# Transformer block: layer norm, shared-KV attention, output projection, second norm, FFN

A Trainium2 kernel in raw Bass for eight cores, and a series of changes to it. Each change is traced through the code, then its result is given.

Each core handles 2048 query rows against 4096 keys; the attention runs as 84 segments of key chunks, one slot per chunk in `CHUNKS`, for 8 head pairs. In a slot the tensor engine forms scores in `sps`, the scalar engine exponentiates them into `ptu`, and `pv_half` matmuls accumulate into `osum`, which lies in the PSUM tensor `obk`. Some chunks, the `OFF` tiles, are exponentiated by the DVE with a polynomial into `peb` and added to `osum` by `pv_off`. Most projections, transposes, `OFF` scores and FFN steps form one list, `USES`, which a tensor and a vector generator walk in the same order through two side banks, counted by `smd` and `sev`. `pace` runs both generators dry when the kernel is built and fixes how many of their items go into each slot; hand-written semaphores order all engines at run time.

## The inputs

The reference program's inputs, by name, type and shape, before any split over the cores:

~~~text
L0_attn_x: float32 [4, 4096, 1024]
L0_attn_query_proj: float32 [16, 64, 1024]
L0_attn_key_proj: float32 [1024, 64]
L0_attn_value_proj: float32 [1024, 64]
L0_attn_output_proj: float32 [1024, 16, 64]
L0_ffn_Win: float32 [1024, 64]
L0_ffn_bin_: float32 [64]
L0_ffn_W1: float32 [64, 16]
L0_ffn_b1: float32 [64, 16]
L0_ffn_W2: float32 [64, 16]
L0_ffn_b2: float32 [64]
L0_ffn_Wout: float32 [64, 1024]
L0_ffn_bout: float32 [1024]
~~~

## The kernel

This version passes the check below. Parts that the changes do not touch are left out, as marked.

~~~python
import contextlib
import math
import numpy as np
import ml_dtypes
import concourse.bass as bass
import concourse.mybir as mybir
from concourse.bass_utils import run_bass_kernel_spmd
from concourse.alu_op_type import AluOpType as ALU
F32 = mybir.dt.float32
BF16 = mybir.dt.bfloat16
AF = mybir.ActivationFunctionType
D = 1024
DCH = 8
NOWN = 2048
NFULL = 4096
NHP = 8
NK = 4
NTW = 512
NTILES = 32
NSLAB = 8
OTILES = 16
EPS = 1e-5
NPT = 8
SEGS = [(0, hp, 4 * sl, 4 * sl + 4) for sl in range(2) for hp in range(4)]
SEGS += [(0, hp, 0, 8) for hp in range(4, NHP)]
SEGS += [(0, hp, 4 * sl, 4 * sl + 4) for sl in range(2, NSLAB) for hp in range(NHP)]
SEGS += [(k, hp, 0, 32) for k in range(1, NK) for hp in range(NHP)]
OFF = {1: [(8, 20), (24, 28)], 2: [(8, 20), (24, 28)], 3: [(8, 26)]}
OFFS = [[] if k == 0 else OFF[k] for k, _, _, _ in SEGS]
CHUNKS = [[c for c in range(a, b) if c not in dict(OFFS[s])] for s, (_, _, a, b) in enumerate(SEGS)]
OFF_TILES = [(s, o) for s in range(len(SEGS)) for o in range(len(OFFS[s]))]
OFF_NO = {t: j for j, t in enumerate(OFF_TILES)}
SEG_AT = [0]
for _c in CHUNKS:
    SEG_AT.append(SEG_AT[-1] + len(_c))
NG = SEG_AT[-1]
SEG_OF = [s for s in range(len(SEGS)) for _ in CHUNKS[s]]
NE = 4
SCORE_SCALE = 0.125 * math.log2(math.e) * 2.0 ** 23
POLY = (2.0441215200, 2.6636315355, -2.2010429926, 14.1465820490)
POLY_SHIFT = 6
POLY_SCALE = (1 + POLY[0] + POLY[1]) * (1 + POLY[2] + POLY[3])
LAST = NK - 1
GROUPS = [[4 * b + t for t in range(4)] for b in range(LAST)] + [[12, 13], [14, 15]]
GROUP_OF = {t: gi for gi, ts in enumerate(GROUPS) for t in ts}
def last_part(s):
    return SEGS[s][3] == 32
def queries_of(s):
    k, i, a, b = SEGS[s]
    return [("Q", k, c) for c in ([i] if k < LAST else [2 * (i % 4), 2 * (i % 4) + 1])]
def pv_at(s, r):
    d = 1 if SEGS[s][0] == 0 else 2
    if r < d:
        return []
    if r < 3 * d:
        return list(range(3 * (r - d), 3 * (r - d) + 3))
    return [2 * r, 2 * r + 1]
def phase_a_order():
    def slab(s):
        return [("tr", i, 0) for i in range(4 * s, 4 * s + 4)] + [("K", s, 0)]
    def q(k, *chunks):
        return [("Q", k, c) for c in chunks]
    tr = slab(1)
    o = [("V", 0, 0)] + q(0, 1) + tr[:1] + q(0, 2) + tr[1:2] + q(0, 3) + tr[2:3] + q(0, 4) + tr[3:]
    o += [("V", 1, 0)] + q(0, 5, 6, 7)
    for s in range(2, NSLAB):
        o += slab(s) + [("V", s, 0)]
    return o + q(1, *range(NHP))
def output_parts(b):
    op = [[("op", 4 * b + t, h) for h in range(2)] for t in range(4)]
    fo = [("fo", 4 * b + t, h) for t in range(4) for h in range(2)]
    return op + [[], [("s2", b, 0)], fo[0:4], fo[4:8]]
def later_order():
    o = []
    for p in range(24):
        k, i = 1 + p // NHP, p % NHP
        if i == 0:
            parts = output_parts(k - 1)
        seg = len(SEGS) - 24 + p
        o += [("E", OFF_NO[seg, j], h) for j in range(p > 0, len(OFFS[seg])) for h in range(2)]
        o += [("Q", k + 1, i)] if k < LAST else []
        if k < LAST:
            o += parts[i]
        elif i < 4:
            o += parts[2 * i] + parts[2 * i + 1]
        else:
            o += [[("op", 12, 0), ("op", 12, 1), ("op", 13, 0), ("op", 13, 1)],
                  [("s2", 3, 0)],
                  [("fo", t, h) for t in (12, 13) for h in range(2)],
                  [("oq", t, h) for t in (14, 15) for h in range(2)]][i - 4]
        o += [("E", OFF_NO[seg + 1, 0], h) for h in range(2)] if p < 23 and OFFS[seg + 1] else []
    return o + [("ot", LAST, NHP - 1)]
USES = phase_a_order() + later_order()
USE_NO = {u: n for n, u in enumerate(USES)}
def slab_buf(s):
    return s if s < 4 else 4 if s % 2 == 0 else 0
def heads_moved(n):
    k = 8 * LAST
    return 16 * (n // 2 + 1) if n < k else 16 * (k // 2) + 32 * ((n - k) // 2 + 1)
class Dry:
    def wait_ge(self, *a, **k):
        return self
    then_inc = matmul = transpose = tensor_copy = tensor_scalar = tensor_tensor = wait_ge
    scalar_tensor_tensor = bn_stats = bn_aggr = wait_ge
SLOT = 92
SCORES = 22
SWITCH = 20
HALF = 12
PIECE = 22
PE_LAG = 25
TR_LAG = 6
def pace(pe_side, dve_side):
    at = {}
    moves = []
    now = [-2]
    def note(name, value, later=0):
        at[name, value] = now[0] + later
        if name in ("trd", "otd"):
            moves.append((name, value - 1))
    def ok(need, lag):
        return all(v <= 0 or at.get((name, v), 1 << 30) <= now[0] - lag for name, v in need)
    pe, dve = pe_side(Dry(), note), dve_side(Dry(), note)
    head = {"pe": next(pe), "dve": next(dve)}
    counts = {w: {} for w in ("pe_s", "pe_v", "pe", "dve_s", "dve_v", "dve")}
    def run(which, gen, where):
        counts[where][now[0]] = counts[where].get(now[0], 0) + 1
        head[which] = next(gen, None)
    def force(want, where):
        n = 0
        while not ok(want, -TR_LAG):
            mm = [("smd", v if name == "sev" else USE_NO["E", v - 1, 1] + 1)
                  for name, v in want if v > 0]
            if not ok(mm, 0) and ok(head["pe"], -TR_LAG):
                run("pe", pe, "pe" + where)
                n += 1
            else:
                assert head["dve"] is not None and ok(head["dve"][0], -TR_LAG), (now, head)
                run("dve", dve, "dve" + where)
        return n
    pe_lag = dve_lag = 0
    for g in range(-2, NG + 1):
        now[0] = g
        forced = 0
        if g + 2 < NG:
            s = SEG_OF[g + 2]
            mc = CHUNKS[s][g + 2 - SEG_AT[s]]
            want = [("sev", USE_NO.get(q, -1) + 1) for q in queries_of(s)]
            want.append(("sev", USE_NO.get(("K", mc // 4, 0), -1) + 1))
            if g == -2:
                want.append(("sev", USE_NO["V", 0, 0] + 1))
            forced += force(want, "_s")
        ends = [s for s in range(len(SEGS)) if g == SEG_AT[s + 1]]
        for s in ends:
            if last_part(s):
                note("onr", 8 * SEGS[s][0] + SEGS[s][1] + 1)
                note("otd", 8 * SEGS[s][0] + SEGS[s][1] + 1, TR_LAG)
            dve_lag += 110 if last_part(s) else 75
        if g < 0 or g >= NG:
            continue
        s = SEG_OF[g]
        halves = pv_at(s, g - SEG_AT[s])
        want = [("sev", USE_NO["V", CHUNKS[s][h // 2] // 4, 0] + 1) for h in halves]
        off = [o for o, (_, r) in enumerate(OFFS[s]) if r == g - SEG_AT[s]]
        j = OFF_NO[s, off[0]] + 1 if off else 0
        forced += force(want + [("exv", j)], "_v")
        if off:
            note("epv", j)
        pe_lag = min(pe_lag + PIECE * forced, PE_LAG)
        t = SCORES + HALF * (len(halves) + 2 * len(off)) + (SWITCH if halves or forced else 0)
        switch = 0 if halves or forced else SWITCH
        while head["pe"] is not None and ok(head["pe"], 1):
            if pe_lag + t + switch + PIECE - SLOT > (PE_LAG if g >= 14 else 75):
                break
            run("pe", pe, "pe")
            t += switch + PIECE
            switch = 0
        pe_lag = max(0, pe_lag + t - SLOT)
        room = SLOT + (20 if g + 1 in SEG_AT else 115)
        while head["dve"] is not None and ok(head["dve"][0], 1) and dve_lag + head["dve"][1] <= room:
            dve_lag += head["dve"][1]
            run("dve", dve, "dve")
        dve_lag = max(0, dve_lag - SLOT)
    return counts, moves
def build_nc():
    nc = bass.Bass("TRN2", target_bir_lowering=False)
    x_own = nc.dram_tensor("x_own", [NOWN, D], F32, kind="ExternalInput").ap()
    x_oth = nc.dram_tensor("x_oth", [NOWN, D], F32, kind="ExternalInput").ap()
    wq_d = nc.dram_tensor("wq", [NHP, 128, DCH * 128], F32, kind="ExternalInput").ap()
    wk_d = nc.dram_tensor("wk", [128, DCH * 64], F32, kind="ExternalInput").ap()
    wv_d = nc.dram_tensor("wv", [128, DCH * 64], F32, kind="ExternalInput").ap()
    wp_d = nc.dram_tensor("wp", [128, DCH * D], F32, kind="ExternalInput").ap()
    win_d = nc.dram_tensor("win2", [128, DCH * 128], F32, kind="ExternalInput").ap()
    wout_d = nc.dram_tensor("wout2", [128, D], F32, kind="ExternalInput").ap()
    w1p_d = nc.dram_tensor("w1p", [128, 8], F32, kind="ExternalInput").ap()
    b1p_d = nc.dram_tensor("b1p", [128, 8], F32, kind="ExternalInput").ap()
    w2p_d = nc.dram_tensor("w2p", [128, 8], F32, kind="ExternalInput").ap()
    bin2_d = nc.dram_tensor("bin2", [128, 1], F32, kind="ExternalInput").ap()
    b2h_d = nc.dram_tensor("b2h", [128, 1], F32, kind="ExternalInput").ap()
    bout_d = nc.dram_tensor("boutbc", [128, D], F32, kind="ExternalInput").ap()
    ident_d = nc.dram_tensor("ident", [128, 128], BF16, kind="ExternalInput").ap()
    out_d = nc.dram_tensor("out", [NOWN, D], F32, kind="ExternalOutput").ap()
# ... lines 202 to 204 left out
    def xtile(i):
        return xo_r[i] if i < OTILES else xt_r[i - OTILES]
    st = contextlib.ExitStack()
    with st:
        def sbuf(name, shape, dt):
            return st.enter_context(nc.sbuf_tensor(name, shape, dt))
        def psum(name, shape):
            return st.enter_context(nc.psum_tensor(name, shape, F32))
        def sem(name):
            return st.enter_context(nc.semaphore("sem_" + name))
# ... lines 215 to 238 left out
        qt = sbuf("qt", [128, 2, NHP, NTW], BF16)
        ot = sbuf("ot", [128, 2, NHP, NTW], BF16)
        ptu = sbuf("ptu", [128, NPT, 1024], BF16)
        xbuf = sbuf("xbuf", [128, 4, D], F32)
        r1u = sbuf("r1u", [128, 4, D], BF16)
        oacc = sbuf("oacc", [128, NHP, 2, 260], F32)
        zrec = sbuf("zrec", [128, 2, 2, 4, 1], F32)
        on = sbuf("on", [128, 2, 4, 128], BF16)
        g2b = sbuf("g2b", [128, NTW], BF16)
        s2sb = sbuf("s2sb", [128, NTW], F32)[:, :]
        hz = [sbuf(f"hz{q}", [128, NTW], F32)[:, :] for q in range(2)]
        hr = [sbuf(f"hr{q}", [128, NTW], F32)[:, :] for q in range(2)]
        gacc = [sbuf(f"gacc{q}", [128, NTW], F32)[:, :] for q in range(2)]
        zt = [hz[0][:, 0:256], hz[0][:, 256:512], hz[1][:, 0:256], hz[1][:, 256:512]]
        warm = sbuf("warm", [128, 1], F32)
        lnp = sbuf("lnp", [128, 1], F32)
        r2t = r1t[:, 4]
        peb = r1t[:, 0].rearrange("p c t -> p (c t)").rearrange("p (n x) -> p n x", n=NE)
        etmp = oacc[:, :, :, :].rearrange("p a b c -> p (a b c)")
        ez, em, eu, ew = (etmp[:, 1024 * i:1024 * (i + 1)] for i in range(4))
        ez_i, em_i = ez.bitcast(mybir.dt.int32), em.bitcast(mybir.dt.int32)
        sps = [psum("spa", [128, 1024]), psum("spb", [128, 1024])]
        obk = psum("ob", [128, 1024])
        side = [psum("sda", [128, NTW]), psum("sdb", [128, NTW])]
        osum = obk[:, :].rearrange("p (h x) -> p h x", h=2)[:, :, 0:260]
        idl = sem("ident_load")
        small = sem("small_loads")
        xl = [sem(f"xload{q}") for q in range(4)]
        xol = [sem(f"xload_pool{q}") for q in range(4)]
        xtl = [sem(f"xtra_load{q}") for q in range(4)]
        wkl, wvl, wpl, winl, woutl = (sem(n + "_load") for n in ("wk", "wv", "wp", "win", "wout"))
# ... lines 270 to 278 left out
        bns = sem("bn_stats")
        agg = sem("ln_aggr")
        nrm = sem("normed")
        sev = sem("side_evac")
        oev = sem("o_evac")
        rcp = sem("z_recip")
# ... lines 285 to 288 left out
        pol = sem("poly_step")
        exv = sem("exped_by_dve")
        opt = sem("tail_out_proj")
        xad = sem("tail_x_added")
# ... lines 293 to 317 left out
        def wait_x(e, li):
            if 4 <= li < 8:
                e.wait_ge(xtl[li - 4], 16)
            elif li >= NTILES + 4:
                e.wait_ge(xol[li % 4], 16 * ((li - NTILES) // 4))
            else:
                e.wait_ge(xl[li % 4], 16 * (li // 4 + (li < 4)))
        def xt(li):
            return xtra[:, li - 4, :] if 4 <= li < 8 else xbuf[:, li % 4, :]
        def wait_ev(e, n):
            if n >= 0:
                e.wait_ge(sev, n + 1)
        kbank = [sps[1][:, 512:640], obk[:, 0:128]]
        qbank = [obk[:, 512 + 128 * i:640 + 128 * i] for i in range(3)] + [sps[1][:, 0:128]]
        def queries(k, i, hh):
            rows = slice(64 * hh, 64 * hh + 64)
            if k < LAST:
                return qt[rows, k % 2, i, :]
            return qt[rows, k % 2, 2 * (i % 4):2 * (i % 4) + 2, 256 * (i // 4):256 * (i // 4) + 256]
        def pe_side(te, note):
            for n, (kind, a, b) in enumerate(USES):
                bank = side[n % 2]
                free = ("sev", n - 1)
                if kind == "tr":
                    yield [free, ("nrm", a + 1)]
                    wait_ev(te, n - 2)
                    te.wait_ge(nrm, a + 1)
                    view = bank[:, :].bitcast(BF16)
                    for j in range(DCH):
# ... lines 347 to 443 left out
        def pv_half(te, s, h):
            k, hp, a, b = SEGS[s]
            n = len(CHUNKS[s])
            i, hd = h // 2, h % 2
            g = SEG_AT[s] + i
            for c in range(4):
                r = te.matmul(osum[:, hd, c * 65:(c + 1) * 65],
                              ptu[:, g % NPT, hd * 512 + c * 128:hd * 512 + (c + 1) * 128],
                              vab[:, CHUNKS[s][i], :], start=(i == 0 and c == 0), stop=(i == n - 1),
                              skip_group_check=True)
            if h == 2 * n - 1:
                r.then_inc(pvd, 1)
        def pv_off(te, s, o):
            j = OFF_NO[s, o]
            te.wait_ge(exv, j + 1)
            for hd in range(2):
                for c in range(4):
                    r = te.matmul(osum[:, hd, c * 65:(c + 1) * 65],
                                  peb[:, j % NE, hd * 512 + c * 128:hd * 512 + (c + 1) * 128],
                                  vab[:, OFFS[s][o][0], :], start=False, stop=False, skip_group_check=True)
            r.then_inc(epv, 1)
        def ln_stats_a(v, li):
            q = li % 4
            wait_x(v, li)
            v.bn_stats(lnst[:, q, 0:6], xt(li)[:, 0:512])
        def ln_stats_b(v, li):
            q = li % 4
            v.bn_stats(lnst[:, q, 6:12], xt(li)[:, 512:1024]).then_inc(bns, 1)
            v.wait_ge(bns, li + 1)
            v.bn_aggr(lnmv[:, q, :], lnst[:, q, :]).then_inc(agg, 1)
        def ln_stats(v, li):
            ln_stats_a(v, li)
            ln_stats_b(v, li)
        def ln_norm(v, li):
            q = li % 4
            v.wait_ge(rsd, li + 1)
            if 4 <= li < 8:
                v.wait_ge(ptr, li - 3)
            elif li < NTILES + 4:
                if li >= 8:
                    v.wait_ge(smd, USE_NO["tr", li - 4, 0] + 1)
            else:
                v.wait_ge(trl[q], 16 * ((li - NTILES) // 4))
            v.tensor_scalar(r1u[:, q, :], xt(li), lnmv[:, q, 0:1], rstd[:, q, :],
                            op0=ALU.subtract, op1=ALU.mult).then_inc(nrm, 1)
        def dve_side(v, note):
            stats = norms = 4
            late = []
            for n, (kind, a, b) in enumerate(USES):
                ahead = [u[1] for u in USES[n:n + 4] if u[0] == "tr" and n]
                while ahead and stats <= ahead[-1]:
# ... lines 495 to 498 left out
                    stats += 1
                    note("agg", stats)
                ahead = [u[1] for u in USES[n:n + 2] if u[0] == "tr" and n]
                while ahead and norms <= ahead[-1]:
                    yield [("agg", norms + 1)], 82
                    ln_norm(v, norms)
                    norms += 1
                    note("nrm", norms)
                bank = side[n % 2]
                yield [("smd", n + 1), ("onr", 8 if (kind, a) == ("E", 0) else 0)], 42 if kind in ("V", "ot") else 70
                v.wait_ge(smd, n + 1)
                if kind == "E":
                    j = a
                    if b == 0 and j == 0:
                        v.wait_ge(onr, 8)
                    elif b == 0:
                        v.wait_ge(exv, j)
                    v.tensor_scalar(ez_i[:, b * 512:(b + 1) * 512], bank[:], (127 - POLY_SHIFT) * 2.0 ** 23,
                                    0.0, op0=ALU.add, op1=ALU.max).then_inc(sev, 1)
                elif kind == "tr":
                    v.tensor_copy(r1t[:, slab_buf(a // 4), :, (a % 4) * 128:(a % 4 + 1) * 128],
                                  bank[:, :].bitcast(BF16).rearrange("p (j t) -> p j t", t=128)
                                  ).then_inc(sev, 1)
                elif kind == "K":
                    v.tensor_scalar(k2t[:, a * 512:(a + 1) * 512], bank[:], SCORE_SCALE, None,
                                    op0=ALU.mult).then_inc(sev, 1)
                elif kind == "V":
                    v.tensor_copy(vab[:, 4 * a:4 * a + 4, 0:64],
                                  bank[:, 0:256].rearrange("p (m d) -> p m d", d=64)).then_inc(sev, 1)
                elif kind == "Q":
                    v.tensor_copy(qt[:, a % 2, b, :], bank[:]).then_inc(sev, 1)
                elif kind == "ot":
                    i, q0 = b % 4, 256 * (b // 4)
                    v.tensor_copy(ot[:, a % 2, 2 * i:2 * i + 2, q0:q0 + 256],
                                  bank[:, :].bitcast(BF16)[:, 0:512].rearrange("p (c t) -> p c t", c=2)
                                  ).then_inc(sev, 1)
                elif kind in ("op", "oq"):
                    t = a % 4
                    if b == 0:
                        wait_x(v, NTILES + a)
                    xh = xbuf[:, t, b * 512:(b + 1) * 512]
                    v.tensor_tensor(xh, xh, bank[:], op=ALU.add).then_inc(sev, 1)
                elif kind == "s2":
                    w = 128 * len(GROUPS[a])
                    v.tensor_copy(s2sb[:, 0:w], bank[:, 0:w]).then_inc(sev, 1)
                else:
                    t = a % 4
                    xh = xbuf[:, t, b * 512:(b + 1) * 512]
                    v.tensor_tensor(xh, xh, bank[:], op=ALU.add).then_inc(sev, 1)
                    note("sev", n + 1)
                    yield [], 70
                    v.wait_ge(sev, n + 1)
                    if a == 0 and b == 0:
                        v.wait_ge(boutl, 16)
                    v.tensor_tensor(xh, xh, boutbc[:, b * 512:(b + 1) * 512], op=ALU.add).then_inc(bad, 1)
                note("sev", n + 1)
                if kind == "E" and b == 1:
                    yield [], 72
                    v.wait_ge(sev, n + 1)
                    v.tensor_scalar(em_i, ez_i, 0x7FFFFF, 0x3F800000, op0=ALU.bitwise_and,
                                    op1=ALU.bitwise_or).then_inc(pol, 1)
# ... lines 560 to 562 left out
                    v.wait_ge(pol, 5 * j + 1)
                    v.scalar_tensor_tensor(eu, em, POLY[0], em, op0=ALU.add, op1=ALU.mult).then_inc(pol, 1)
                    yield [], 125
                    v.scalar_tensor_tensor(ew, em, POLY[2], em, op0=ALU.add, op1=ALU.mult).then_inc(pol, 1)
                    yield [], 125
                    v.wait_ge(pol, 5 * j + 4)
                    v.scalar_tensor_tensor(ew, ew, POLY[3], ez, op0=ALU.add, op1=ALU.mult).then_inc(pol, 1)
                    yield [("epv", j - NE + 1)], 125
                    v.wait_ge(pol, 5 * j + 5)
                    if j >= NE:
                        v.wait_ge(epv, j - NE + 1)
                    v.scalar_tensor_tensor(peb[:, j % NE, :], eu, POLY[1], ew, op0=ALU.add,
                                           op1=ALU.mult).then_inc(exv, 1)
                    note("exv", j + 1)
                if late:
                    li = late.pop()
                    yield [("agg", li + 1)], 82
                    ln_norm(v, li)
                    note("trd", li + 1, TR_LAG)
                if kind == "op" and b == 1:
                    li = NTILES + a
                    yield [], 70
                    v.wait_ge(sev, n + 1)
                    ln_stats_a(v, li)
                    yield [], 90
                    ln_stats_b(v, li)
                    note("agg", li + 1)
                    if n + 1 < len(USES) and USES[n + 1][0] == "op":
                        late.append(li)
                    else:
                        yield [("agg", li + 1)], 82
                        ln_norm(v, li)
                        note("trd", li + 1, TR_LAG)
                if kind == "s2":
                    f = 16 * a
                    v.wait_ge(sev, n + 1)
                    for p in range(8):
                        yield [], 60
                        z, hh = hz[p % 2][:, 0:w], hr[p % 2][:, 0:w]
                        ga, gb = gacc[p % 2][:, 0:w], gacc[(p + 1) % 2][:, 0:w]
                        v.tensor_scalar(z, s2sb[:, 0:w], w1p[:, p:p + 1], b1adj[:, p:p + 1],
                                        op0=ALU.mult, op1=ALU.add).then_inc(ffn, 1)
                        yield [], 60
                        v.wait_ge(ffn, f + 2 * p + 1)
                        v.tensor_scalar(hh, z, 0.0, w2p[:, p:p + 1], op0=ALU.max,
                                        op1=ALU.mult).then_inc(ffn, 1)
                        if p:
                            yield [], 75
                            v.wait_ge(ffn, f + 2 * p + 2)
                        if p == 1:
                            v.scalar_tensor_tensor(ga, hr[0][:, 0:w], b2h[:], hh, op0=ALU.add,
                                                   op1=ALU.add).then_inc(gac, 1)
                        elif 1 < p < 7:
                            v.wait_ge(gac, 6 * a + p - 1)
                            v.tensor_tensor(ga, gb, hh, op=ALU.add).then_inc(gac, 1)
                        elif p == 7:
                            v.wait_ge(gac, 6 * a + 6)
                            v.tensor_tensor(g2b[:, 0:w], gb, hh, op=ALU.add).then_inc(g2c, 1)
                    note("g2c", a + 1)
        counts, moves = pace(pe_side, dve_side)
        def run(gen, n):
            for _ in range(n):
                next(gen, None)
        block = st.enter_context(nc.Block())
        @block.tensor
        def _(te):
# ... lines 629 to 631 left out
            for step in range(5):
                if step < 4:
                    te.wait_ge(nrm, step + 1)
                    if step >= 2:
                        te.wait_ge(pta, step - 1)
# ... lines 637 to 663 left out
            for g in range(-2, NG):
# ... lines 665 to 668 left out
                if g + 2 < NG:
                    s = SEG_OF[g + 2]
                    k, hp, a, b = SEGS[s]
                    r = g + 2 - SEG_AT[s]
                    if r == 0 and s > 0:
                        wait_ev(te, max(USE_NO.get(q, -1) for q in queries_of(s)))
                    if s == 0:
                        te.wait_ge(kev, min(r + 2, 4))
                    elif k == 0 and hp == 0 and (a + r) % 4 == 0:
                        wait_ev(te, USE_NO["K", (a + r) // 4, 0])
                    if g >= 0:
                        te.wait_ge(ex, g + 1)
                    mc = CHUNKS[s][r]
                    for hh in range(2):
                        mm = te.matmul(sps[g % 2][:, hh * 512:(hh + 1) * 512],
                                       k2t[64 * hh:64 * hh + 64, mc * 128:(mc + 1) * 128],
                                       queries(k, hp, hh), start=True, stop=True)
# ... lines 686 to 706 left out
            run(gen, 1 << 20)
            wait_ev(te, USE_NO["ot", LAST, NHP - 1])
            for t in GROUPS[-1]:
                for h in range(2):
# ... lines 711 to 716 left out
            for n, t in enumerate(GROUPS[-1]):
                te.wait_ge(xad, n + 1)
                for h in range(2):
                    te.matmul(sps[t % 2][:, h * 512:(h + 1) * 512], ones1[:],
                              boutbc[0:1, h * 512:(h + 1) * 512], start=True, stop=False)
                te.wait_ge(nrm, NTILES + t + 1)
                view = side[n][:, :].bitcast(BF16)
                for j in range(DCH):
# ... lines 725 to 732 left out
            r.then_inc(s2t, 1)
            te.wait_ge(g2c, len(GROUPS))
            for t in GROUPS[-1]:
                for h in range(2):
# ... lines 737 to 739 left out
        def o_out(v, s):
            k, hp, a, b = SEGS[s]
            v.wait_ge(pvd, s + 1)
            if k == 0:
# ... lines 744 to 762 left out
        def _(v):
            ln_stats(v, 0)
            ln_stats(v, 1)
            ln_norm(v, 0)
            ln_norm(v, 1)
            ln_stats(v, 2)
            ln_norm(v, 2)
            ln_stats(v, 3)
            ln_norm(v, 3)
            v.wait_ge(ptr, 4)
            v.tensor_copy(r1t[:, 0, :, 384:512],
                          side[1][:, :].bitcast(BF16).rearrange("p (j t) -> p j t", t=128)).then_inc(ptv, 1)
            v.wait_ge(qmm, 1)
            v.tensor_copy(qt[:, 0, 0, 0:384], obk[:, 512:896]).then_inc(qev, 1)
            v.wait_ge(qmm, 2)
            v.tensor_copy(qt[:, 0, 0, 384:512], qbank[3]).then_inc(qev, 1)
            gen = dve_side(v, lambda *a: None)
            next(gen)
            for g in range(-2, NG + 1):
                run(gen, counts["dve_s"].get(g, 0))
                if g > 0 and g in SEG_AT:
                    o_out(v, SEG_AT.index(g) - 1)
                if g == SEG_AT[32]:
                    v.wait_ge(small, 16 * 5)
                    v.scalar_tensor_tensor(b1adj[:], w1p[:], bin2[:], b1p[:], op0=ALU.mult, op1=ALU.add)
                run(gen, counts["dve_v"].get(g, 0))
                run(gen, counts["dve"].get(g, 0))
            run(gen, 1 << 20)
            for n, t in enumerate(GROUPS[-1]):
                li = NTILES + t
                v.wait_ge(opt, n + 1)
                v.tensor_tensor(xbuf[:, t % 4, :], xbuf[:, t % 4, :], sps[t % 2][:], op=ALU.add).then_inc(xad, 1)
                v.wait_ge(xad, n + 1)
                ln_stats(v, li)
                ln_norm(v, li)
            v.wait_ge(rtt, 2)
            v.tensor_copy(r2t[:, :, 384:512], side[1][:, :].bitcast(BF16).rearrange("p (j t) -> p j t", t=128)
                          ).then_inc(rtv, 1)
            for p in range(8):
                v.wait_ge(rel, p + 1)
                dst = g2b[:, 256:512] if p == 7 else gacc[p % 2][:, 0:256]
                if p == 0:
                    v.tensor_scalar(dst, zt[p % 4], w2p[:, p:p + 1], b2h[:], op0=ALU.mult,
                                    op1=ALU.add).then_inc(gtl, 1)
                else:
                    v.wait_ge(gtl, p)
                    v.scalar_tensor_tensor(dst, zt[p % 4], w2p[:, p:p + 1], gacc[(p + 1) % 2][:, 0:256],
                                           op0=ALU.mult, op1=ALU.add).then_inc(g2c if p == 7 else gtl, 1)
            for t in GROUPS[-1]:
                for h in range(2):
                    v.wait_ge(fot, 2 * (t - GROUPS[-1][0]) + h + 1)
                    xh = xbuf[:, t % 4, h * 512:(h + 1) * 512]
                    v.tensor_tensor(xh, xh, sps[t % 2][:, h * 512:(h + 1) * 512], op=ALU.add).then_inc(oad, 1)
        @block.scalar
        def _(sc):
            sc.wait_ge(wset, 1)
            sc.activation(warm[:], warm[:], AF.Exp)
            sc.wait_ge(wkl, 16)
            sc.activation(wkb[:, :, 64:128], wkb[:, :, 0:64], AF.Copy).then_inc(wkd, 1)
            for step in range(5):
                if step < 3:
                    sc.wait_ge(ptr, step + 1)
                    sc.activation(r1t[:, 0, :, step * 128:(step + 1) * 128],
                                  side[step % 2][:, :].bitcast(BF16).rearrange("p (j t) -> p j t", t=128),
                                  AF.Copy).then_inc(pta, 1)
                i = step - 1
                if i >= 0:
                    sc.wait_ge(kmm, i + 1)
                    sc.activation(k2t[:, i * 128:(i + 1) * 128], kbank[i % 2], AF.Copy,
                                  scale=SCORE_SCALE).then_inc(kev, 1)
            for g in range(NG):
                sc.wait_ge(smm, g + 1)
                sc.activation(ptu[:, g % NPT, :], sps[g % 2][:], AF.Exp, bias=lnp[:],
                              scale=0.125 / SCORE_SCALE).then_inc(ex, 1)
            sc.wait_ge(rtt, 1)
            sc.activation(r2t[:, :, 256:384], side[0][:, :].bitcast(BF16).rearrange("p (j t) -> p j t", t=128),
                          AF.Copy).then_inc(rta, 1)
            sc.wait_ge(s2t, 1)
            for p in range(8):
                if p >= 4:
                    sc.wait_ge(gtl, p - 3)
                sc.activation(zt[p % 4], obk[:, 0:256], AF.Relu, bias=b1adj[:, p:p + 1],
                              scale=w1p[:, p:p + 1]).then_inc(rel, 1)
            for n, t in enumerate(GROUPS[-1]):
                sc.wait_ge(oad, 2 * n + 2)
                sc.dma_start(out_r[t][:, 512:1024], xbuf[:, t % 4, 512:1024]).then_inc(osa, 16)
            sc.wait_ge(osa, 32)
        def rstd_of(e, li):
            q = li % 4
            e.wait_ge(agg, li + 1)
            e.tensor_scalar(lnve[:, q, :], lnmv[:, q, 1:2], EPS, None, op0=ALU.add).then_inc(veps, 1)
            e.wait_ge(veps, li + 1)
            e.tensor_tensor(rstd[:, q, :], lnve[:, q, :], mhalf[:], op=ALU.pow).then_inc(rsd, 1)
        @block.gpsimd
        def _(e):
            e.dma_start(wkb[:, :, 0:64], wk_d.rearrange("p (j m) -> p j m", m=64)).then_inc(wkl, 16)
            e.dma_start(wqb[:, 0], wq_d[0].rearrange("p (j m) -> p j m", m=128)).then_inc(wql[0], 16)
            e.memset(lnp[:], math.log(POLY_SCALE) - POLY_SHIFT * math.log(2.0))
            e.memset(warm[:], 0.0).then_inc(wset, 1)
            e.memset(mhalf[:], -0.5)
            e.memset(ones1[:], 1.0)
            e.memset(vab[:, :, 64:65], 1.0).then_inc(pset, 1)
            e.wait_ge(pset, 1)
            for i in range(NTILES):
                rstd_of(e, i)
                if i == 2:
                    e.dma_start(wvb[:], wv_d.rearrange("p (j m) -> p j m", m=64)).then_inc(wvl, 16)
                for c in {2: [1], 3: [2], 4: [3], 5: [4], 6: [5], 7: [6], 8: [7]}.get(i, []):
                    e.dma_start(wqb[:, c], wq_d[c].rearrange("p (j m) -> p j m", m=128)).then_inc(wql[c], 16)
                if i == 20:
                    e.dma_start(winb[:], win_d.rearrange("p (j m) -> p j m", m=128)).then_inc(winl, 16)
                    e.dma_start(woutb[:], wout_d).then_inc(woutl, 16)
                if i >= 24:
                    c = i - 24
                    e.wait_ge(nrm, 8)
                    e.dma_start(wpb[:, c, :], wp_d[:, c * D:(c + 1) * D]).then_inc(wpl, 16)
            for ts in GROUPS[:-1]:
                for t in ts:
                    rstd_of(e, NTILES + t)
                for t in ts:
                    e.wait_ge(bad, 2 * t + 2)
                    e.dma_start(out_r[t], xbuf[:, t % 4, :]).then_inc(ost[t % 4], 16)
                for t in ts:
                    if t + 4 < OTILES:
                        e.wait_ge(ost[t % 4], 16 * (t // 4 + 1))
                        e.dma_start(xbuf[:, t % 4, :], xo_r[t + 4]).then_inc(xol[t % 4], 16)
            for t in GROUPS[-1]:
                rstd_of(e, NTILES + t)
            for q in range(4):
                e.wait_ge(ost[q], 16 * (NK if q < 2 else NK - 1))
        def tile_transpose(e, li, dst):
            e.wait_ge(nrm, li + 1)
            e.dma_start_transpose(dst, r1u[:, li % 4, :]).then_inc(trl[li % 4], 16)
        def head_transpose(e, k, i):
            n = 8 * k + i
            if i == 0 and k >= 2:
                wait_ev(e, USE_NO["op", 4 * (k - 2) + 3, 1])
            e.wait_ge(onr, n + 1)
            if k < LAST:
                e.dma_start_transpose(ot[:, k % 2, i, :].rearrange("p (c t) -> p c t", c=4),
                                      on[:, n % 2].rearrange("p c t -> p (c t)")).then_inc(otl[n % 2], 16)
# ... lines 904 to 910 left out
        def _(e):
            e.dma_start(identb[:], ident_d).then_inc(idl, 16)
            for i in range(4):
                e.dma_start(xbuf[:, i, :], xtile(i)).then_inc(xl[i], 16)
            for i in range(4, 8):
                wait_x(e, i - 2)
                e.dma_start(xt(i), xtile(i)).then_inc(xtl[i - 4], 16)
            for i in range(8, NTILES):
                e.wait_ge(nrm, i - 7 if i < 12 else i - 3)
                e.dma_start(xt(i), xtile(i)).then_inc(xl[i % 4], 16)
                if i == 12:
                    e.dma_start(w1p[:], w1p_d).then_inc(small, 16)
                    e.dma_start(b1p[:], b1p_d).then_inc(small, 16)
                    e.dma_start(w2p[:], w2p_d).then_inc(small, 16)
                    e.dma_start(bin2[:], bin2_d).then_inc(small, 16)
                    e.dma_start(b2h[:], b2h_d).then_inc(small, 16)
                if i == 24:
                    e.dma_start(boutbc[:], bout_d).then_inc(boutl, 16)
            for t in range(4):
                e.wait_ge(nrm, NTILES - 3 + t)
                e.dma_start(xbuf[:, t, :], xo_r[t]).then_inc(xl[t], 16)
            for kind, n in moves:
                if kind == "otd":
                    if n < 8 * NK - 1:
                        head_transpose(e, n // 8, n % 8)
                    continue
                t = n - NTILES
                if t == GROUPS[GROUP_OF[t]][0]:
                    wait_ev(e, USE_NO["s2", GROUP_OF[t] - 1, 0] if t else USE_NO["V", 6, 0])
                tile_transpose(e, n, r2t[:, :, t % 4 * 128:t % 4 * 128 + 128])
            for n, t in enumerate(GROUPS[-1]):
                e.wait_ge(oad, 2 * n + 1)
                e.dma_start(out_r[t][:, 0:512], xbuf[:, t % 4, 0:512]).then_inc(osp, 16)
            e.wait_ge(osp, 32)
    return nc
_NC_CACHE = {}
def _get_nc():
    if "nc" not in _NC_CACHE:
        _NC_CACHE["nc"] = build_nc()
    return _NC_CACHE["nc"]
# ... lines 951 to 965 left out
    def chunks(w):
        return np.ascontiguousarray(w.reshape(DCH, 128, -1).transpose(1, 0, 2).reshape(128, -1))
# ... lines 968 to 991 left out
def kernel(**inputs):
    in_maps = host_prep(inputs)
    nc = _get_nc()
    res = run_bass_kernel_spmd(nc, in_maps, core_ids=list(range(8)))
    out = np.empty((4, 4096, 1024), np.float32)
    for c in range(8):
        b, h = c // 2, c % 2
        out[b, h * NOWN:(h + 1) * NOWN] = np.asarray(res.results[c]["out"])
    return out
~~~

## The check

Each version is built for the chip and then run in the instruction-level simulator with its race detector on. The run must end, and the outputs must be finite and agree with the reference within bounds. A version can fail by a data race (a PSUM bank conflict among them), a semaphore race, a deadlock, NaN or inf, wrong values, a read of memory that it has not written, or a refusal by the build. The simulator fills memory that was never written with NaN and refuses most reads of bytes that still belong to an earlier tile.

## Change 1, to the kernel above

~~~diff
--- before.py
+++ after.py
@@ -25,7 +25,7 @@
 SEGS += [(0, hp, 0, 8) for hp in range(4, NHP)]
 SEGS += [(0, hp, 4 * sl, 4 * sl + 4) for sl in range(2, NSLAB) for hp in range(NHP)]
 SEGS += [(k, hp, 0, 32) for k in range(1, NK) for hp in range(NHP)]
-OFF = {1: [(8, 20), (24, 28)], 2: [(8, 20), (24, 28)], 3: [(8, 26)]}
+OFF = {1: [(8, 16), (24, 28)], 2: [(8, 16), (24, 28)], 3: [(8, 20)]}
 OFFS = [[] if k == 0 else OFF[k] for k, _, _, _ in SEGS]
 CHUNKS = [[c for c in range(a, b) if c not in dict(OFFS[s])] for s, (_, _, a, b) in enumerate(SEGS)]
 OFF_TILES = [(s, o) for s in range(len(SEGS)) for o in range(len(OFFS[s]))]
@@ -38,8 +38,7 @@
 NE = 4
 SCORE_SCALE = 0.125 * math.log2(math.e) * 2.0 ** 23
 POLY = (2.0441215200, 2.6636315355, -2.2010429926, 14.1465820490)
-POLY_SHIFT = 6
-POLY_SCALE = (1 + POLY[0] + POLY[1]) * (1 + POLY[2] + POLY[3])
+POLY_SHIFT = 6.207302235
 LAST = NK - 1
 GROUPS = [[4 * b + t for t in range(4)] for b in range(LAST)] + [[12, 13], [14, 15]]
 GROUP_OF = {t: gi for gi, ts in enumerate(GROUPS) for t in ts}
@@ -66,6 +65,7 @@
     for s in range(2, NSLAB):
         o += slab(s) + [("V", s, 0)]
     return o + q(1, *range(NHP))
+QUERIES_IN = [[], [], [], [], [0, 1, 2], [3], [4, 5], [6, 7]]
 def output_parts(b):
     op = [[("op", 4 * b + t, h) for h in range(2)] for t in range(4)]
     fo = [("fo", 4 * b + t, h) for t in range(4) for h in range(2)]
@@ -78,7 +78,8 @@
             parts = output_parts(k - 1)
         seg = len(SEGS) - 24 + p
         o += [("E", OFF_NO[seg, j], h) for j in range(p > 0, len(OFFS[seg])) for h in range(2)]
-        o += [("Q", k + 1, i)] if k < LAST else []
+        o += [("Q", k + 1, c) for c in QUERIES_IN[i]] if k < LAST else []
+        o += [("E", OFF_NO[seg + 1, 0], h) for h in range(2)] if p < 23 and OFFS[seg + 1] else []
         if k < LAST:
             o += parts[i]
         elif i < 4:
@@ -88,7 +89,6 @@
                   [("s2", 3, 0)],
                   [("fo", t, h) for t in (12, 13) for h in range(2)],
                   [("oq", t, h) for t in (14, 15) for h in range(2)]][i - 4]
-        o += [("E", OFF_NO[seg + 1, 0], h) for h in range(2)] if p < 23 and OFFS[seg + 1] else []
     return o + [("ot", LAST, NHP - 1)]
 USES = phase_a_order() + later_order()
 USE_NO = {u: n for n, u in enumerate(USES)}
@@ -103,18 +103,20 @@
     then_inc = matmul = transpose = tensor_copy = tensor_scalar = tensor_tensor = wait_ge
     scalar_tensor_tensor = bn_stats = bn_aggr = wait_ge
 SLOT = 92
+FIRST_SLOT = 140
 SCORES = 22
 SWITCH = 20
 HALF = 12
 PIECE = 22
-PE_LAG = 25
+PE_LAG = 10
 TR_LAG = 6
 def pace(pe_side, dve_side):
     at = {}
     moves = []
     now = [-2]
+    pe_lag = dve_lag = 0
     def note(name, value, later=0):
-        at[name, value] = now[0] + later
+        at[name, value] = now[0] + later + (dve_lag / SLOT if name in ("sev", "exv", "nrm", "agg") else 0)
         if name in ("trd", "otd"):
             moves.append((name, value - 1))
     def ok(need, lag):
@@ -137,9 +139,9 @@
                 assert head["dve"] is not None and ok(head["dve"][0], -TR_LAG), (now, head)
                 run("dve", dve, "dve" + where)
         return n
-    pe_lag = dve_lag = 0
     for g in range(-2, NG + 1):
         now[0] = g
+        slot = SLOT if g >= 16 else FIRST_SLOT
         forced = 0
         if g + 2 < NG:
             s = SEG_OF[g + 2]
@@ -169,7 +171,7 @@
         t = SCORES + HALF * (len(halves) + 2 * len(off)) + (SWITCH if halves or forced else 0)
         switch = 0 if halves or forced else SWITCH
         while head["pe"] is not None and ok(head["pe"], 1):
-            if pe_lag + t + switch + PIECE - SLOT > (PE_LAG if g >= 14 else 75):
+            if pe_lag + t + switch + PIECE - slot > PE_LAG:
                 break
             run("pe", pe, "pe")
             t += switch + PIECE
@@ -179,7 +181,7 @@
         while head["dve"] is not None and ok(head["dve"][0], 1) and dve_lag + head["dve"][1] <= room:
             dve_lag += head["dve"][1]
             run("dve", dve, "dve")
-        dve_lag = max(0, dve_lag - SLOT)
+        dve_lag = max(0, dve_lag - slot)
     return counts, moves
 def build_nc():
     nc = bass.Bass("TRN2", target_bir_lowering=False)
@@ -251,7 +253,6 @@
         gacc = [sbuf(f"gacc{q}", [128, NTW], F32)[:, :] for q in range(2)]
         zt = [hz[0][:, 0:256], hz[0][:, 256:512], hz[1][:, 0:256], hz[1][:, 256:512]]
         warm = sbuf("warm", [128, 1], F32)
-        lnp = sbuf("lnp", [128, 1], F32)
         r2t = r1t[:, 4]
         peb = r1t[:, 0].rearrange("p c t -> p (c t)").rearrange("p (n x) -> p n x", n=NE)
         etmp = oacc[:, :, :, :].rearrange("p a b c -> p (a b c)")
@@ -832,7 +833,7 @@
                                   scale=SCORE_SCALE).then_inc(kev, 1)
             for g in range(NG):
                 sc.wait_ge(smm, g + 1)
-                sc.activation(ptu[:, g % NPT, :], sps[g % 2][:], AF.Exp, bias=lnp[:],
+                sc.activation(ptu[:, g % NPT, :], sps[g % 2][:], AF.Exp,
                               scale=0.125 / SCORE_SCALE).then_inc(ex, 1)
             sc.wait_ge(rtt, 1)
             sc.activation(r2t[:, :, 256:384], side[0][:, :].bitcast(BF16).rearrange("p (j t) -> p j t", t=128),
@@ -857,7 +858,6 @@
         def _(e):
             e.dma_start(wkb[:, :, 0:64], wk_d.rearrange("p (j m) -> p j m", m=64)).then_inc(wkl, 16)
             e.dma_start(wqb[:, 0], wq_d[0].rearrange("p (j m) -> p j m", m=128)).then_inc(wql[0], 16)
-            e.memset(lnp[:], math.log(POLY_SCALE) - POLY_SHIFT * math.log(2.0))
             e.memset(warm[:], 0.0).then_inc(wset, 1)
             e.memset(mhalf[:], -0.5)
             e.memset(ones1[:], 1.0)
~~~

The change moves the first `OFF` slot of each segment earlier, reorders `Q` and `E` uses, makes `POLY_SHIFT` fractional, drops the `lnp` bias and its tensor, and adds `FIRST_SLOT` and DVE lag to `pace`. Two things are to be checked: whether the DVE's `peb` tiles and the scalar engine's `ptu` tiles carry the same scale, and whether every `sev` and `exv` count awaited by the tensor engine is still reached.

K is multiplied by `SCORE_SCALE` before it enters `k2t`. The activation multiplies by `0.125 / SCORE_SCALE` and, with no bias, writes the plain exponential, so `ptu` has factor 1. On the DVE the two polynomial factors at `em` = 1 are 1 + 2.04412 + 2.66363 = 5.70775 and 1 - 2.20104 + 14.14658 = 12.94554. Their product is 73.890, which is 2 to the power 6.2073. `(127 - POLY_SHIFT) * 2.0 ** 23` removes that power; its fraction only moves the mantissa at which the polynomial is taken. `peb` has factor 1 too.

`OFF` still names 2, 2 and 1 tiles per segment, so 40 tiles. `range(p > 0, len(OFFS[seg]))` and the pair for `seg + 1` list them as j = 0 to 39, each raising `exv` once. `QUERIES_IN` holds 0 to 7 once each. Both generators walk `USES`, every vector branch raises `sev` once, and `run(gen, 1 << 20)` drains the rest. The delay in `note` stays below 225/92, about 2.4 slots, inside the 6 that `force` accepts, so each awaited count is reached.

Verdict: it passes the check.

Result: the version passed the check.

## Change 2, on top of change 1

~~~diff
--- before.py
+++ after.py
@@ -176,8 +176,8 @@
             run("pe", pe, "pe")
             t += switch + PIECE
             switch = 0
-        pe_lag = max(0, pe_lag + t - SLOT)
-        room = SLOT + (20 if g + 1 in SEG_AT else 115)
+        pe_lag = max(0, pe_lag + t - slot)
+        room = slot + (20 if g + 1 in SEG_AT else 115)
         while head["dve"] is not None and ok(head["dve"][0], 1) and dve_lag + head["dve"][1] <= room:
             dve_lag += head["dve"][1]
             run("dve", dve, "dve")
~~~

The change makes `pace` use `slot` in place of `SLOT` when it reduces `pe_lag` and when it sets `room`. Two things are to be checked: whether the `counts` and `moves` from `pace` leave the tensor, vector and sync streams an order without a circular wait, and whether every `r1t`, `k2t` and `vab` write in the first slots is ordered against its matmul reads by semaphores.

`slot` is 140 while g is below 16 and 92 afterwards, so `room` becomes 160 or 255 in the first slots only. Items enter a slot through `run`, and both the free loops and `force` test the head's needs with `ok`, which reads what `note` recorded. The walk is therefore a serial order with every need ahead of its user, and `moves` is appended during it. The DVE delay is at most 255/92 = 2.8 slots, under the 6 that `force` accepts. No stream waits for something placed behind it, so there is no circle.

Wait counts come from `USE_NO`, not from budgets. Each part of `k2t` and `vab` is written once; scores wait for `kev` or for `USE_NO["K", (a + r) // 4, 0]`, and `want` names V's `sev` before the halves. `slab_buf` gives 0, 1, 2, 3, 4, 0, 4, 0 for `r1t`. A copy waits for `smd` n + 1, and the old slab's readers stand earlier in `USES`; the Trainium skill's PSUM page states that matmuls complete in program order. Each write is ordered.

Verdict: it passes the check.

Result: the version passed the check.

## Change 3, on top of change 1

~~~diff
--- before.py
+++ after.py
@@ -76,19 +76,19 @@
         k, i = 1 + p // NHP, p % NHP
         if i == 0:
             parts = output_parts(k - 1)
+        if k < LAST:
+            rest = [("Q", k + 1, c) for c in QUERIES_IN[i]] + parts[i]
+        elif i < 4:
+            rest = parts[2 * i] + parts[2 * i + 1]
+        else:
+            rest = [[("op", 12, 0), ("op", 12, 1), ("op", 13, 0), ("op", 13, 1)],
+                    [("s2", 3, 0)],
+                    [("fo", t, h) for t in (12, 13) for h in range(2)],
+                    [("oq", t, h) for t in (14, 15) for h in range(2)]][i - 4]
         seg = len(SEGS) - 24 + p
-        o += [("E", OFF_NO[seg, j], h) for j in range(p > 0, len(OFFS[seg])) for h in range(2)]
-        o += [("Q", k + 1, c) for c in QUERIES_IN[i]] if k < LAST else []
-        o += [("E", OFF_NO[seg + 1, 0], h) for h in range(2)] if p < 23 and OFFS[seg + 1] else []
-        if k < LAST:
-            o += parts[i]
-        elif i < 4:
-            o += parts[2 * i] + parts[2 * i + 1]
-        else:
-            o += [[("op", 12, 0), ("op", 12, 1), ("op", 13, 0), ("op", 13, 1)],
-                  [("s2", 3, 0)],
-                  [("fo", t, h) for t in (12, 13) for h in range(2)],
-                  [("oq", t, h) for t in (14, 15) for h in range(2)]][i - 4]
+        here = [("E", OFF_NO[seg, j], h) for j in range(p > 0, len(OFFS[seg])) for h in range(2)]
+        ahead = [("E", OFF_NO[seg + 1, 0], h) for h in range(2)] if p < 23 and OFFS[seg + 1] else []
+        o += here + rest[:1] + ahead + rest[1:]
     return o + [("ot", LAST, NHP - 1)]
 USES = phase_a_order() + later_order()
 USE_NO = {u: n for n, u in enumerate(USES)}
@@ -171,7 +171,7 @@
         t = SCORES + HALF * (len(halves) + 2 * len(off)) + (SWITCH if halves or forced else 0)
         switch = 0 if halves or forced else SWITCH
         while head["pe"] is not None and ok(head["pe"], 1):
-            if pe_lag + t + switch + PIECE - slot > PE_LAG:
+            if pe_lag + t + switch + PIECE - SLOT > (PE_LAG if g >= 14 else 75):
                 break
             run("pe", pe, "pe")
             t += switch + PIECE
@@ -588,7 +588,7 @@
                     yield [], 90
                     ln_stats_b(v, li)
                     note("agg", li + 1)
-                    if n + 1 < len(USES) and USES[n + 1][0] == "op":
+                    if USES[n + 1][0] != "s2":
                         late.append(li)
                     else:
                         yield [("agg", li + 1)], 82
~~~

The change puts the next segment's first `E` pair after the first entry of `rest`, restores the earlier form of the PE limit in `pace`, and defers `ln_norm` unless `s2` follows. Two things are to be checked: whether each `ln_norm` held in `late` is issued before the `s2` use that needs its tile, and whether `exv` reaches the count each `pv_off` awaits under the new order of `USES`.

Only an `op` with b == 1 appends to `late`, and `if late:` pops in the very next use, before that use could append, so at most one tile is held. For k = 1 and 2 the fourth tile's `op` ends i = 3; the next use is an `E` of `here` at i = 4, which issues the norm, while `s2` stands at i = 5 behind a `Q`. For k = 3 `here` is empty. After `("op", 11, 1)` comes `s2` itself, as `rest[:1]`, so `USES[n + 1][0] != "s2"` is false and `ln_norm` goes out at once. Tile 13 at i = 4 is the same. Each norm precedes its `s2`.

`here` lists tiles 0 and 1 at p = 0, `ahead` lists 2, then 3 and 4 follow at p = 1, and so on to 39 at p = 22. Tile j raises `exv` to j + 1, which is what `pv_off` awaits. Its last step waits for `epv` at j - 3, raised by `pv_off` of tile j - 4, which awaits `exv` j - 3. The chain falls by four each time, and `force(want + [("exv", j)], "_v")` places tile j's items no later than its slot. The counts are reached.

Verdict: it passes the check.

Result: the version passed the check.

## Change 4, on top of change 3

~~~diff
--- before.py
+++ after.py
@@ -171,17 +171,17 @@
         t = SCORES + HALF * (len(halves) + 2 * len(off)) + (SWITCH if halves or forced else 0)
         switch = 0 if halves or forced else SWITCH
         while head["pe"] is not None and ok(head["pe"], 1):
-            if pe_lag + t + switch + PIECE - SLOT > (PE_LAG if g >= 14 else 75):
+            if pe_lag + t + switch + PIECE - slot > PE_LAG:
                 break
             run("pe", pe, "pe")
             t += switch + PIECE
             switch = 0
-        pe_lag = max(0, pe_lag + t - SLOT)
-        room = SLOT + (20 if g + 1 in SEG_AT else 115)
+        pe_lag = max(0, pe_lag + t - slot)
+        room = slot + (20 if g + 1 in SEG_AT else 115)
         while head["dve"] is not None and ok(head["dve"][0], 1) and dve_lag + head["dve"][1] <= room:
             dve_lag += head["dve"][1]
             run("dve", dve, "dve")
-        dve_lag = max(0, dve_lag - slot)
+        dve_lag = max(0, dve_lag - SLOT)
     return counts, moves
 def build_nc():
     nc = bass.Bass("TRN2", target_bir_lowering=False)
@@ -253,6 +253,7 @@
         gacc = [sbuf(f"gacc{q}", [128, NTW], F32)[:, :] for q in range(2)]
         zt = [hz[0][:, 0:256], hz[0][:, 256:512], hz[1][:, 0:256], hz[1][:, 256:512]]
         warm = sbuf("warm", [128, 1], F32)
+        lnp = sbuf("lnp", [128, 1], F32)
         r2t = r1t[:, 4]
         peb = r1t[:, 0].rearrange("p c t -> p (c t)").rearrange("p (n x) -> p n x", n=NE)
         etmp = oacc[:, :, :, :].rearrange("p a b c -> p (a b c)")
@@ -588,7 +589,7 @@
                     yield [], 90
                     ln_stats_b(v, li)
                     note("agg", li + 1)
-                    if USES[n + 1][0] != "s2":
+                    if n + 1 < len(USES) and USES[n + 1][0] == "op":
                         late.append(li)
                     else:
                         yield [("agg", li + 1)], 82
~~~

The change uses `slot` in the PE budget and `room`, subtracts `SLOT` from `dve_lag`, allocates an unused `lnp`, and defers `ln_norm` only when `op` follows. Two things are to be checked: whether the times `note` derives from `dve_lag` still yield `counts` free of circular waits, and whether an `ln_norm` issued directly after `op` has its `rsd` and `trl` waits met without later vector work.

In the first 16 slots `room` is at most 140 + 115 = 255, and subtracting 92 leaves up to 163; the end of a four-chunk segment adds 75, giving at most 238. Later `room` is at most 207, which leaves 115, and a last part adds 110, giving at most 225. `note` therefore delays a count by no more than 255/92 = 2.8 slots. `force` accepts times up to 6 slots ahead, so any noted count satisfies it, and the free loops merely hold an item for a few slots. Every item still runs behind its noted needs, so the walk is a serial order without a circle.

An immediate `ln_norm` follows `ln_stats_b`, which raises `agg`. GpSimd's `rstd_of` for that tile comes behind the earlier group's output transfers; these wait for `bad`, raised by `fo` uses that precede this `op` in `USES`. So `rsd` needs no later vector work. For tiles 36 and up `trl` counts the transpose of tile li - 4, an earlier group's entry in `moves`; tiles 32 to 35 wait for `smd` instead. Both waits are met by earlier work. `lnp` adds 4 bytes per partition.

Verdict: it passes the check.

Result: the version passed the check.

## Change 5, on top of change 3

~~~diff
--- before.py
+++ after.py
@@ -25,7 +25,7 @@
 SEGS += [(0, hp, 0, 8) for hp in range(4, NHP)]
 SEGS += [(0, hp, 4 * sl, 4 * sl + 4) for sl in range(2, NSLAB) for hp in range(NHP)]
 SEGS += [(k, hp, 0, 32) for k in range(1, NK) for hp in range(NHP)]
-OFF = {1: [(8, 16), (24, 28)], 2: [(8, 16), (24, 28)], 3: [(8, 20)]}
+OFF = {1: [(8, 20), (24, 28)], 2: [(8, 20), (24, 28)], 3: [(8, 26)]}
 OFFS = [[] if k == 0 else OFF[k] for k, _, _, _ in SEGS]
 CHUNKS = [[c for c in range(a, b) if c not in dict(OFFS[s])] for s, (_, _, a, b) in enumerate(SEGS)]
 OFF_TILES = [(s, o) for s in range(len(SEGS)) for o in range(len(OFFS[s]))]
@@ -88,7 +88,8 @@
         seg = len(SEGS) - 24 + p
         here = [("E", OFF_NO[seg, j], h) for j in range(p > 0, len(OFFS[seg])) for h in range(2)]
         ahead = [("E", OFF_NO[seg + 1, 0], h) for h in range(2)] if p < 23 and OFFS[seg + 1] else []
-        o += here + rest[:1] + ahead + rest[1:]
+        late = rest[0][0] not in ("s2", "fo")
+        o += here + rest[:late] + ahead + rest[late:]
     return o + [("ot", LAST, NHP - 1)]
 USES = phase_a_order() + later_order()
 USE_NO = {u: n for n, u in enumerate(USES)}
@@ -171,13 +172,13 @@
         t = SCORES + HALF * (len(halves) + 2 * len(off)) + (SWITCH if halves or forced else 0)
         switch = 0 if halves or forced else SWITCH
         while head["pe"] is not None and ok(head["pe"], 1):
-            if pe_lag + t + switch + PIECE - SLOT > (PE_LAG if g >= 14 else 75):
+            if pe_lag + t + switch + PIECE - slot > PE_LAG:
                 break
             run("pe", pe, "pe")
             t += switch + PIECE
             switch = 0
-        pe_lag = max(0, pe_lag + t - SLOT)
-        room = SLOT + (20 if g + 1 in SEG_AT else 115)
+        pe_lag = max(0, pe_lag + t - slot)
+        room = slot + (20 if g + 1 in SEG_AT else 115)
         while head["dve"] is not None and ok(head["dve"][0], 1) and dve_lag + head["dve"][1] <= room:
             dve_lag += head["dve"][1]
             run("dve", dve, "dve")
~~~

The change returns `OFF` to the later slots, puts the `ahead` pair before a leading `s2` or `fo`, and uses `slot` in the PE and DVE budgets of `pace`. Two things are to be checked: whether an `ln_norm` left in `late` when `E` follows `op` is issued before `s2` needs its tile, and whether `peb` slots are reused only after `epv` shows them read.

For k = 3 `here` is empty, and `rest[0]` is `s2` or `fo` at i = 2, 3, 5 and 6, so `ahead` comes first there. After `("op", 11, 1)` the list runs `E` half 0, `E` half 1, `s2`. The test against `"s2"` is true, tile 43 goes into `late`, and `if late:` pops it at the end of the first `E` half, because the polynomial block needs b == 1. Tile 45, from `("op", 13, 1)`, follows the same path at i = 5. Both norms are issued one use before the second half and two before `s2`.

`peb[:, j % NE, :]` has four slots. From tile 4 on, its writer waits for `epv` at j - 3, which the last matmul of `pv_off` for tile j - 4 raises. The Trainium skill's TensorE page states that matmuls start and end in program order, so all eight reads are over. Tiles 0 to 3 fill `r1t[:, 0]`, last read for slab 7 by uses whose `smd` the DVE has awaited. Slots 20 and 28 of 30, and 26 of 31, precede the slot that raises `pvd`.

Verdict: it passes the check.

Result: the version passed the check.
